# A change to a kernel

A Trainium2 kernel in raw Bass. Each change is traced through the code before it is run; then its result is given, and at the end why.

## The inputs

From the reference program:

~~~python
kernel_name = 'mk_xattn_ffn_d2_seqx_r4_1fb8e3'
~~~

The reference program's inputs, by name, type and shape:

~~~text
x: float32 [2, 1024, 256]
ctx_1024: float32 [2, 64, 256]
L0_xattn_Wq: float32 [256, 256]
L0_xattn_bq: float32 [256]
L0_xattn_Wk: float32 [256, 256]
L0_xattn_bk: float32 [256]
L0_xattn_Wv: float32 [256, 256]
L0_xattn_bv: float32 [256]
L0_xattn_Wo: float32 [256, 256]
L0_xattn_bo: float32 [256]
L0_ffn_ln1_g: float32 [256]
L0_ffn_ln1_b: float32 [256]
L0_ffn_Wqkv: float32 [256, 768]
L0_ffn_bqkv: float32 [768]
L0_ffn_Wo: float32 [256, 256]
L0_ffn_bo: float32 [256]
L0_ffn_ln2_g: float32 [256]
L0_ffn_ln2_b: float32 [256]
L0_ffn_gate_w: float32 [256, 8]
L0_ffn_W1: float32 [8, 256, 1024]
L0_ffn_b1: float32 [8, 1024]
L0_ffn_W2: float32 [8, 1024, 256]
L0_ffn_b2: float32 [8, 256]
L0_ffn_rW1: float32 [256, 1024]
L0_ffn_rb1: float32 [1024]
L0_ffn_rW2: float32 [1024, 256]
L0_ffn_rb2: float32 [256]
L0_ffn_coef_w: float32 [256, 2]
L0_ffn_coef_b: float32 [2]
L1_xattn_Wq: float32 [256, 256]
L1_xattn_bq: float32 [256]
L1_xattn_Wk: float32 [256, 256]
L1_xattn_bk: float32 [256]
L1_xattn_Wv: float32 [256, 256]
L1_xattn_bv: float32 [256]
L1_xattn_Wo: float32 [256, 256]
L1_xattn_bo: float32 [256]
L1_ffn_W1: float32 [4, 256, 1024]
L1_ffn_b1: float32 [4, 1024]
L1_ffn_W2: float32 [4, 1024, 256]
L1_ffn_b2: float32 [4, 256]
L1_ffn_Wu: float32 [256, 1]
L1_ffn_bu: float32 [1]
~~~

## The kernel

This version passes the check below. Parts that the changes do not touch are left out, as marked.

~~~python
from collections import namedtuple
from contextlib import ExitStack
import concourse.bass as bass
from concourse import mybir
ALU = mybir.AluOpType
# ... lines 6 to 11 stand in the diff
T = B * S
NT = T // P
NBLK = T // 512
KD = D // P
H, DH = 16, 16
CTX = 64
FF = 1024
KF = FF // P
E0, E0R, E1 = 8, 9, 4
EPS = 1e-5
SCALE = 0.25
# ... lines 23 to 28 stand in the diff
H_FREE = 4
QPART = (0, 0, 1, 0, 2, 1)
# ... lines 31 to 44 stand in the diff
    with ctx:
        def sb(name, shape, dt=F32):
            return ctx.enter_context(nc.sbuf_tensor(name, shape, dt))
        def sem(name):
            return ctx.enter_context(nc.semaphore(name))
        x = sb("x", [P, NT, D])
        xT = sb("xT", [P, KD, T])
        attn = xT[:, :, :].rearrange("p k t -> p (k t)").rearrange("p (t d) -> p t d", d=D)
# ... lines 53 to 60 stand in the diff
        BQ0, BK0, BQS, BKS, BQ1, BK1, G1, B1, G2, B2 = range(10)
        rows = sb("rows", [P, 6, D])
# ... lines 63 to 65 left out
        b1_0 = sb("b1_0", [P, E0R, KF])
# ... lines 67 to 71 left out
        first8 = sb("first8", [P, E0])
        stats = sb("stats", [P, NT, 6])
        mv = sb("mv", [P, NT, 2])
        std = sb("std", [P, NT])
        rstd = sb("rstd", [P, NT])
# ... lines 77 to 88 stand in the diff
            v = AR[:, off[0]:off[0] + n]
            off[0] += n
            assert off[0] <= ARENA, off[0]
            return v.bitcast(dt) if dt != F32 else v
        off[0] = 0
# ... lines 94 to 99 left out
        pbuf = at(3 * 1024).rearrange("p (n c) -> p n c", n=3)
        pT = at(2 * 8 * 512).rearrange("p (n h q) -> p n h q", n=2, h=8)
# ... lines 102 to 111 stand in the diff
        qstk, kstk = stk[:NSTK], stk[NSTK:]
        vones = at(NT * H // 2 * 48).rearrange("p (t h c) -> p t h c", t=NT, c=48)
# ... lines 114 to 116 left out
        mrow = at(32)
        rres = at(2 * 512).rearrange("p (n q) -> p n q", n=2)
# ... lines 119 to 133 stand in the diff
        load = sem("load")
        load2 = sem("load2")
        wload = sem("wload")
        const = sem("const")
# ... lines 138 to 141 left out
        F = [FSems(*[sem(f"f{n}_{name}") for name in F_SEMS]) for n in range(2)]
# ... lines 143 to 149 left out
        ones_ready = sem("ones_ready")
# ... lines 151 to 166 left out
        so_psum = sem("so_psum")
# ... lines 168 to 171 left out
        r_step = sem("r_step")
        r_exp = sem("r_exp")
        r_step1 = sem("r_step1")
# ... lines 175 to 184 stand in the diff
        @block.sync
        def _(sp):
            def ld(dst, src):
                sp.dma_start(dst, src).then_inc(load, 16)
# ... lines 189 to 195 left out
            ld(pair_mask[:, :], A["pair_mask"])
            for tile, name in ((wq, "Wq0"), (wk, "Wk0"), (wv, "Wv0"), (wo, "Wo0")):
# ... lines 198 to 215 stand in the diff
                    sp.wait_ge(av_done, 32 * (u - NSTK + 1))
                for parts, which, dst in ((QPART, 0, qstk), (KPART, 1, kstk)):
# ... lines 218 to 235 left out
            def experts(n, a1, a2, count):
                f = F[n]
                def one(e, par):
                    sp.wait_ge(f.o_psum, PAR_O + NT * (e - 1))
                    sp.dma_start(w1[:, par, :, :], a1[bass.ds(e, 1)].rearrange("a (k p) f -> p (a k) f", p=P))\
                        .then_inc((f.weights0, f.weights1)[par], 16)
                    sp.dma_start(w2[:, par, :, :], a2[bass.ds(e, 1)].rearrange("a (k p) f -> p (a k) f", p=P))\
                        .then_inc((f.weights0, f.weights1)[par], 16)
                with sp.Fori(0, count // 2) as pair:
                    one(pair * 2, 0)
# ... lines 246 to 254 stand in the diff
            experts(1, A["W1_1"], A["W2_1"], E1)
            sp.wait_ge(F[1].o_free, PAR_O + NT * E1)
            sp.dma_start(out.rearrange("(t p) d -> p t d", p=P), x[:, :, :]).then_inc(out_stored, 16)
            sp.wait_ge(out_stored, 16)
        @block.tensor
        def _(pe):
            mm = nc.tensor.matmul
            def turn_norm(n):
                s = LN[n]
                for t in range(NT):
                    pe.wait_ge(s.normed, t + 1)
                    if t >= 4:
                        pe.wait_ge(s.xt_ready, t - 3)
                    for k in range(KD):
                        last = nc.tensor.transpose(PS[:, t % 4, k * P:(k + 1) * P],
                                                   xn[:, t % 4, k * P:(k + 1) * P], ident[:, :])
                    last.then_inc(s.turned, 1)
            def cross(n):
                s = X[n]
# ... lines 274 to 291 stand in the diff
                        if m == 0:
                            pe.wait_ge(ln.xt_ready, 4 * blk + 4)
                        if i >= 2:
                            pe.wait_ge(s.q_ready, i - 1)
                        for k in range(KD):
# ... lines 297 to 304 stand in the diff
                    if t >= 2:
                        pe.wait_ge(s.s_shifted, t - 1)
# ... lines 307 to 344 left out
                for t in range(NT):
                    if t + 1 < NT:
                        scores(t + 1)
                    turn_p(t)
# ... lines 349 to 355 stand in the diff
                        for blk in range(NBLK):
                            i = (w * KD + m) * NBLK + blk
                            if i < 4:
                                pe.wait_ge(LN[1].xt_ready, 4 * blk + 4)
# ... lines 360 to 433 left out
                for t in range(NT + 1):
# ... lines 435 to 443 left out
                    if t >= 1:
# ... lines 445 to 451 left out
                        last.then_inc(so_psum, 1)
            def route(n):
# ... lines 454 to 460 stand in the diff
                    pe.wait_ge(X[1].x_done, NT)
                for t in range(NT):
                    for k in range(KD):
# ... lines 464 to 470 stand in the diff
                last.then_inc(F[n].ct_psum, 1)
                pe.wait_ge(F[n].ct_ready, 1)
                b2 = (b2_0, b2_1)[n]
                for t in range(NT):
# ... lines 475 to 482 stand in the diff
                    pe.wait_ge((s.weights0, s.weights1)[par], 32 + 16 * (e - par))
                    for tb in range(NBLK + 1):
# ... lines 485 to 513 left out
            cross(0)
            turn_norm(1)
# ... lines 516 to 533 stand in the diff
                    run(std[:, :], vtmp[:, :], ACT.Sqrt, bias=eps[:, :]).then_inc(s.std, 1)
                for t in range(NT):
                    act.wait_ge(s.turned, t + 1)
                    dst, src = xT[:, :, t * P:(t + 1) * P], PS[:, t % 4, 0:D].rearrange("p (k t) -> p k t", k=KD)
                    if gain is None:
                        run(dst, src, ACT.Copy).then_inc(s.xt_ready, 1)
                    else:
                        for k in range(KD):
                            last = run(dst[:, k, :], src[:, k, :], ACT.Identity, bias=cols[:, bias, k:k + 1],
                                       scale=cols[:, gain, k:k + 1])
                        last.then_inc(s.xt_ready, 1)
# ... lines 545 to 551 stand in the diff
                for i in range(KD * NBLK):
                    m, blk = divmod(i, NBLK)
                    act.wait_ge(s.q_psum, i + 1)
                    run(qT[:, m, blk * 512:(blk + 1) * 512], PS[:, 6 + i % 2, :], ACT.Identity,
                        bias=cols[:, bq, m:m + 1]).then_inc(s.q_ready, 1)
# ... lines 557 to 559 left out
                def evacuate(t):
                    blk, sub = divmod(t, 4)
                    act.wait_ge(s.pt_psum, t + 1)
                    if sub == 0 and blk >= 2:
                        act.wait_ge(s.av_ready, KD * (blk - 1))
                    run(pT[:, blk % 2, 0:4, sub * P:(sub + 1) * P],
                        PS[:, 4, :].rearrange("p (h q) -> p h q", h=4), ACT.Copy).then_inc(s.pt_act, 1)
# ... lines 567 to 571 left out
            def self_attention():
# ... lines 573 to 600 left out
                for t in range(NT):
                    act.wait_ge(a_turned, t + 1)
                    if t >= 4:
                        act.wait_ge(so_psum, t - 3)
                    run(aTs[:, t % 4, :, :], PS[:, t % 4, 0:D].rearrange("p (k q) -> p k q", k=KD), ACT.Copy)\
# ... lines 606 to 618 stand in the diff
            def experts(n, count):
                s = F[n]
                b1 = (b1_0, b1_1)[n]
                func = (ACT.Gelu, ACT.Relu)[n]
                def one(e):
                    for i in range(NBLK * KF):
                        tb, f = divmod(i, KF)
                        act.wait_ge(s.h_psum, 32 * e + i + 1)
                        if f == 0:
                            act.wait_ge(s.o_psum, PAR_O + 16 * e + 4 * (tb - 1))
                        run(hT[:, tb % 2, f, :], PS[:, i % 4, :], func,
# ... lines 630 to 635 stand in the diff
            for a in range(2):
                run(ctxT2[:, :, :, a, :], PS[:, 7, 0:D].rearrange("p (k b c) -> p k b c", k=KD, b=B), ACT.Copy)\
                    .then_inc(ctx_ready, 1)
            act.wait_ge(const, 1)
            evacuate_norm(0)
            cross(0)
# ... lines 642 to 654 stand in the diff
            v = nc.vector
            def norm(n, src, ready, before, at_least=None):
                s = LN[n]
                for t in range(NT):
                    dve.wait_ge(ready, before + (t + 1 if at_least is None else at_least))
# ... lines 660 to 666 stand in the diff
                scale, steps = rstd, 1
                if n == 1:
                    v.tensor_tensor(vtmp[:, :], mv[:, :, 1], rstd[:, :], ALU.mult).then_inc(s.rstd, 1)
                    dve.wait_ge(s.rstd, 2)
                    v.tensor_tensor(vtmp[:, :], vtmp[:, :], rstd[:, :], ALU.mult).then_inc(s.rstd, 1)
                    dve.wait_ge(s.std, 2)
                    v.reciprocal(rstd2[:, :], std[:, :]).then_inc(s.rstd, 1)
                    dve.wait_ge(s.rstd, 4)
                    v.tensor_tensor(rstd2[:, :], rstd2[:, :], rstd[:, :], ALU.mult).then_inc(s.rstd, 1)
                    dve.wait_ge(s.rstd, 5)
                    scale = rstd2
                for t in range(NT):
                    if t >= 4:
                        dve.wait_ge(s.turned, t - 3)
                    v.tensor_scalar(xn[:, t % 4, :], src[:, t, :], mv[:, t, 0:1], scale[:, t:t + 1],
                                    ALU.subtract, ALU.mult).then_inc(s.normed, 1)
            def cross(n):
                s = X[n]
                bv = (BV0, BV1)[n]
                dve.wait_ge(s.k_ready, 1)
                for b in range(B):
                    for m in range(KD):
# ... lines 689 to 703 stand in the diff
                    v.tensor_reduce(mx[:, t % 3, :], sc, AX_X, ALU.max).then_inc(s.max_ready, 1)
                    dve.wait_ge(s.max_ready, t + 1)
# ... lines 706 to 711 left out
                for t in range(NT):
                    blk, sub = divmod(t, 4)
# ... lines 714 to 822 left out
                def link(ins):
                    n[0] += 1
                    ins.then_inc(r_step, 1)
                    dve.wait_ge(r_step, n[0])
# ... lines 827 to 855 left out
            def route_steps():
                n = [0]
                def link(ins):
                    n[0] += 1
                    ins.then_inc(r_step1, 1)
                    dve.wait_ge(r_step1, n[0])
# ... lines 862 to 872 left out
                on = rt[6][:, 0:NT * E1].rearrange("p (t e) -> p t e", t=NT)
                link(v.tensor_tensor(w, tokens(rt[3]), steps(step_inv), ALU.mult))
# ... lines 875 to 883 stand in the diff
                s = F[n]
                c = (c0, c1)[n]
                def one(e):
                    for t in range(NT):
                        dve.wait_ge(s.o_psum, PAR_O + 16 * e + t + 1)
                        dve.wait_ge(s.o_free, PAR_O - 15 + 16 * e + t)
                        v.scalar_tensor_tensor(out=x[:, t, :], in0=PS[:, 4 + t % 4, 0:D],
                                               scalar=c[:, t, bass.ds(e, 1)], in1=x[:, t, :],
                                               op0=ALU.mult, op1=ALU.add).then_inc(s.o_free, 1)
                with dve.Fori(0, count) as e:
                    one(e)
            dve.wait_ge(load, 16 * 11)
            norm(0, x, load, 16 * 11, 0)
            cross(0)
# ... lines 898 to 909 stand in the diff
            second_biases(1)
            experts(1, E1)
        @block.gpsimd
# ... lines 913 to 918 stand in the diff
                g.memset(credit[:, 3 * n + 2:3 * n + 3], 0.0).then_inc(F[n].o_free, PAR_O)
            def bias(n, row):
                pool.wait_ge(LN[3 * n].normed, NT)
# ... lines 922 to 930 left out
            for c in range(4):
                pool.wait_ge(y_ready, 4 * c + 4)
                g.tensor_tensor(x2[:, 4 * c:4 * c + 4, :], x2[:, 4 * c:4 * c + 4, :],
# ... lines 934 to 939 stand in the diff
    f = {k: np.ascontiguousarray(v) for k, v in i.items()}
# ... lines 941 to 943 left out
    cols = ["L0_xattn_bq", "L0_xattn_bk", None, None, "L1_xattn_bq", "L1_xattn_bk", "L0_ffn_ln1_g", "L0_ffn_ln1_b",
            "L0_ffn_ln2_g", "L0_ffn_ln2_b"]
    bqkv = f["L0_ffn_bqkv"]
    a = {
# ... lines 948 to 961 left out
        "W2_0": np.concatenate([f["L0_ffn_W2"], f["L0_ffn_rW2"][None]]),
# ... lines 963 to 968 stand in the diff
        a[f"W{w}0"] = f[f"L0_xattn_W{w}"]
# ... lines 970 to 984 left out
~~~

## The check

Each version is built for the chip and then run in the instruction-level simulator with its race detector on. The run must end, and the outputs must be finite and agree with the reference within bounds. A version can fail by a data race, a semaphore race, a deadlock, NaN or inf, wrong values, a read of memory that it has not written, or a refusal by the build. The simulator fills memory that was never written with NaN and refuses most reads of bytes that still belong to an earlier tile. The race detector takes semaphore waits and drains, with what follows from them, as order. Queue order serves between TensorE's matmuls and transposes, except in the row-tile case below; on another engine it does not order a compute instruction's write after an earlier compute instruction's read, whatever the distance. It also counts as data races, when nothing orders them, two engines on one PSUM bank and 32-partition quadrant, reads included; two matmuls from different row tiles of one tiling mode into one bank and quadrant; and two Pool instructions in which different Q7 cores both read or both write the same 16 partitions, the cores being counted from each operand's start partition. A wait on an engine's compute instruction covers its earlier compute instructions. Most reads of SBUF or PSUM bytes last written under another tensor's name are refused, padding included.

## Change 1, to the kernel above

~~~diff
--- before.py
+++ after.py
@@ -6,6 +6,7 @@
 ACT = mybir.ActivationFunctionType
 F32 = mybir.dt.float32
 BF16 = mybir.dt.bfloat16
+U32 = mybir.dt.uint32
 AX_X = mybir.AxisListType.X
 P = 128
 B, S, D = 2, 1024, 256
@@ -23,6 +24,7 @@
 NG = H // 4
 NU = B * NG
 QT = S // P
+NSLOT = NT + E0 - 1
 NSTK = 3
 ARENA = 35456
 PAR_O = 20
@@ -31,14 +33,13 @@
 KPART = (0, 1, 0, 2, 0, 1)
 KS = 16 * len(QPART)
 KM = KS + 3
-LN_SEMS = ("stats", "mean_var", "std", "rstd", "normed", "turned", "xt_ready")
+LN_SEMS = ("stats", "std", "rstd", "normed", "turned", "xt_ready")
 LNSems = namedtuple("LNSems", LN_SEMS)
-X_SEMS = ("k_psum", "k_ready", "kbd_ready", "v_psum", "v_biased", "vbd_ready", "q_psum", "q_ready", "s_ready",
+X_SEMS = ("kv_psum", "k_ready", "kv_spread", "v_biased", "q_psum", "q_ready", "s_ready",
           "max_ready", "s_shifted", "p_ready", "pt_psum", "pt_act", "pt_dve", "av_ready", "recip_ready", "at_ready",
           "wo_ready", "x_biased", "x_done")
 XSems = namedtuple("XSems", X_SEMS)
-F_SEMS = ("weights0", "weights1", "h_psum", "h_done", "o_psum", "o_free", "ct_psum", "ct_ready", "b2_psum",
-          "b2_done")
+F_SEMS = ("weights0", "weights1", "h_psum", "h_done", "o_psum", "o_free", "ct_psum", "ct_ready", "b2_done")
 FSems = namedtuple("FSems", F_SEMS)
 def block_kernel(nc, A, out):
     ctx = ExitStack()
@@ -53,8 +54,10 @@
         ident = sb("ident", [P, P])
         head_mask = sb("head_mask", [P, 8])
         pair_mask = sb("pair_mask", [P, 32])
-        w_qkv = sb("w_qkv", [P, KD, 3 * D])
-        w_self_o = sb("w_self_o", [P, KD, D])
+        w_both = sb("w_both", [P, KD * 4 * D])
+        w_qkv = w_both[:, 0:KD * 3 * D].rearrange("p (k d) -> p k d", k=KD)
+        w_self_o = w_both[:, KD * 3 * D:].rearrange("p (k d) -> p k d", k=KD)
+        rw2 = w_both[:, :].rearrange("p (k d) -> p k d", k=KF)
         w_route = sb("w_route", [P, KD, E0 + 2])
         w_u = sb("w_u", [P, KD, 1])
         cols = sb("cols", [P, 12, KD])
@@ -77,12 +80,29 @@
         rstd2 = sb("rstd2", [P, NT])
         vtmp = sb("vtmp", [P, NT])
         eps = sb("eps", [P, 1])
-        credit = sb("credit", [P, 6])
-        ctxm = sb("ctxm", [P, D])
+        credit = sb("credit", [P, 9])
         ctxT = sb("ctxT", [P, KD, P])
         ctxT2 = sb("ctxT2", [P, KD, B, 2, CTX])
         c0 = sb("c0", [P, NT, E0R])
         c1 = sb("c1", [P, NT, E1])
+        rt = [sb(f"rt{n}", [P, NT * E0])[:, :] for n in range(8)]
+        before = sb("before", [P, P])
+        ones = sb("ones", [P, P])
+        tile_edges = sb("tile_edges", [P, NT])
+        slot_index = sb("slot_index", [P, NSLOT])
+        grow = sb("grow", [P, 2, NT, E0])
+        sizes = sb("sizes", [P, 8, E0])
+        fits = sb("fits", [P, NSLOT * E0])
+        eidf = sb("eidf", [P, NSLOT])
+        expert_of = sb("expert_of", [P, NSLOT], U32)
+        posf = sb("posf", [P, NT])
+        slot_of = sb("slot_of", [P, NT], U32)
+        zeros = sb("zeros", [P, D])
+        slot_x = sb("slot_x", [P, 2, D])
+        ctxm = slot_x[:, 0, :]
+        slot_xT = sb("slot_xT", [P, 2, KD, P])
+        slot_y = sb("slot_y", [P, 2, D])
+        slot_b1 = sb("slot_b1", [P, 2, KF])
         AR = sb("arena", [P, ARENA])
         off = [0]
         def at(n, dt=F32):
@@ -102,10 +122,11 @@
         rden = at(2 * 512).rearrange("p (n q) -> p n q", n=2)
         aT = at(2 * KD * 512).rearrange("p (n k q) -> p n k q", n=2, k=KD)
         cross_end = off[0]
-        off[0] = ARENA - 8 * D - 4 * D
+        WE = KD * FF
+        off[0] = 14 * WE + 4 * D
+        assert cross_end <= off[0]
+        xn = at(4 * D).rearrange("p (n d) -> p n d", n=4)
         wq, wk, wv, wo = (at(KD * D).rearrange("p (k d) -> p k d", k=KD) for _ in range(4))
-        xn = at(4 * D).rearrange("p (n d) -> p n d", n=4)
-        assert cross_end <= ARENA - 12 * D
         off[0] = 0
         split = [at(3 * KD * T // 2, BF16).rearrange("p (a k t) -> p a k t", a=3, k=KD) for _ in range(2)]
         stk = [at(4 * S // 2, BF16).rearrange("p (h t) -> p h t", h=4) for _ in range(2 * NSTK)]
@@ -119,15 +140,22 @@
         mres = at(P)
         msplit = at(3 * P // 2, BF16).rearrange("p (a q) -> p a q", a=3)
         rsum = at(2 * 16).rearrange("p (n a) -> p n a", n=2)
-        off[0] = 0
+        w1_all = AR[:, 0:E0 * WE].rearrange("p (e k f) -> p e k f", e=E0, k=KD)
+        w2_all = AR[:, E0 * WE:2 * E0 * WE].rearrange("p (e k d) -> p e k d", e=E0, k=KF)
+        off[0] = 12 * WE
         x2 = at(NT * D).rearrange("p (t d) -> p t d", t=NT)
         aTs = at(4 * KD * P).rearrange("p (n k q) -> p n k q", n=4, k=KD)
+        rhT = AR[:, 14 * WE:16 * WE].rearrange("p (n k t) -> p n k t", n=2, k=KF)
+        rw1 = AR[:, 16 * WE:17 * WE].rearrange("p (k f) -> p k f", k=KD)
+        slot_h = xT[:, :, :].rearrange("p k t -> p (k t)")[:, 0:2 * FF].rearrange("p (n f) -> p n f", n=2)
+        slot_hT = xT[:, :, :].rearrange("p k t -> p (k t)")[:, 2 * FF:4 * FF].rearrange("p (n k q) -> p n k q", n=2, k=KF)
+        gathered_y = AR[:, 0:NT * D].rearrange("p (t d) -> p t d", t=NT)
+        off[0] = NT * D
+        cT = at(T)
         w1 = at(2 * KD * FF).rearrange("p (n k f) -> p n k f", n=2, k=KD)
         w2 = at(2 * KF * D).rearrange("p (n k d) -> p n k d", n=2, k=KF)
         hT = at(2 * KF * 512).rearrange("p (n k t) -> p n k t", n=2, k=KF)
-        cT = at(T)
-        rt = [at(NT * E0) for _ in range(8)]
-        assert off[0] <= ARENA - 12 * D
+        assert off[0] <= 14 * WE
         def v_and_ones(t, h):
             return vones[:, t, h // 2, 16 * (h % 2):16 * (h % 2) + 32]
         PS = ctx.enter_context(nc.psum_tensor("PS", [P, 8, 512], F32))
@@ -175,10 +203,34 @@
         r_exp1 = sem("r_exp1")
         c_ready = [sem("c_ready0"), sem("c_ready1")]
         out_stored = sem("out_stored")
+        zeros_ready = sem("zeros_ready")
+        slots_zeroed = sem("slots_zeroed")
+        w_route_all = sem("w_route_all")
+        rank_psum = sem("rank_psum")
+        place_step = sem("place_step")
+        x2_normed = sem("x2_normed")
+        scattered = sem("scattered")
+        slot_loaded = [sem(f"slot_loaded{n}") for n in range(2)]
+        slot_turned = sem("slot_turned")
+        slot_xt = sem("slot_xt")
+        slot_h_psum = sem("slot_h_psum")
+        slot_h_copied = sem("slot_h_copied")
+        slot_ht_psum = sem("slot_ht_psum")
+        slot_b1_ready = sem("slot_b1_ready")
+        slot_gelu = sem("slot_gelu")
+        slot_y_psum = sem("slot_y_psum")
+        slot_y_copied = sem("slot_y_copied")
+        slot_stored = [sem(f"slot_stored{n}") for n in range(2)]
+        gathered = [sem(f"gathered{n}") for n in range(4)]
+        routed_done = sem("routed_done")
+        slots_in = nc.dram_tensor("slots_in", (NSLOT * P, D), F32, kind="Internal").ap()
+        slots_out = nc.dram_tensor("slots_out", (NSLOT * P, D), F32, kind="Internal").ap()
         NLOAD = [0]
+        LOAD2 = 16 * 16
         def jobs_after(u):
             return 65 * (min(u, NU - 2) + 2) + 2 * (u + 1)
         JOBS = jobs_after(NU - 1)
+        PLACED = 27
         block = ctx.enter_context(nc.Block())
         def w_of(name):
             return A[name].rearrange("(k p) f -> p k f", p=P)
@@ -198,18 +250,22 @@
                 ld(tile, w_of(name))
             assert NLOAD[0] == 16 * 11
             n2 = 0
-            for tile, name in ((w_qkv, "Wqkv"), (w_self_o, "WoS"), (w_route, "w_route")):
-                sp.dma_start(tile[:, :, :], w_of(name)).then_inc(load2, 16)
+            for tile, name in ((w_qkv, "Wqkv"), (w_self_o, "WoS"), (w_route[:, :, :], "w_route")):
+                sp.dma_start(tile, w_of(name)).then_inc(load2, 16)
                 n2 += 16
             for dst, src in ((w_u[:, :, 0], A["w_u"]), (coef_b[:, :], A["coef_b"].unsqueeze(0).broadcast_to([P, 2])),
                              (bu[:, :], A["bu"].unsqueeze(0).broadcast_to([P, 1])),
                              (b1_0[:, :, :], A["b1_0"]), (b1_1[:, :, :], A["b1_1"]),
                              (b2_0[:, :], A["b2_0"]), (b2_1[:, :], A["b2_1"]),
                              (step_inv[:, :], A["step_inv"]), (step_thr[:, :], A["step_thr"]),
-                             (first8[:, :], A["first8"])):
+                             (before[:, :], A["before"]), (tile_edges[:, :], A["tile_edges"]),
+                             (slot_index[:, :], A["slot_index"]), (first8[:, :], A["first8"])):
                 sp.dma_start(dst, src).then_inc(load2, 16)
                 n2 += 16
-            assert n2 == 16 * 13
+            assert n2 == LOAD2
+            sp.wait_ge(zeros_ready, 1)
+            sp.dma_start(slots_in.rearrange("(p j) d -> p j d", j=NSLOT), zeros[:, :].unsqueeze(1).broadcast_to([P, NSLOT, D]))\
+                .then_inc(slots_zeroed, 16)
             def stack_unit(u):
                 b, g = divmod(u, NG)
                 if u >= NSTK:
@@ -246,9 +302,39 @@
                     one(pair * 2 + 1, 1)
                 if count % 2:
                     one(count - 1, 0)
+            def routed_weights(e, which):
+                dst, src, k = ((w1_all, A["W1_0"], KD), (w2_all, A["W2_0"], KF))[which]
+                sp.dma_start(dst[:, e, :, :], src[e].rearrange("(k p) f -> p k f", p=P)).then_inc(w_route_all, 16)
             sp.wait_ge(ring_free, JOBS)
-            experts(0, A["W1_0"], A["W2_0"], E0R)
-            sp.wait_ge(F[0].o_free, PAR_O + NT * E0R)
+            sp.dma_start(rw1, A["W1_0"][E0].rearrange("(k p) f -> p k f", p=P)).then_inc(F[0].weights0, 16)
+            for e in range(E0):
+                routed_weights(e, 0)
+            for e in range(4):
+                routed_weights(e, 1)
+            sp.wait_ge(so_psum, NT)
+            sp.dma_start(rw2, A["W2_0"][E0].rearrange("(k p) f -> p k f", p=P)).then_inc(F[0].weights0, 16)
+            sp.wait_ge(scattered, 16 * NT)
+            routed_weights(4, 1)
+            routed_weights(5, 1)
+            def load_slots(j, par):
+                sp.wait_ge(slot_turned, j - 1)
+                sp.dma_start(slot_x[:, par, :], slots_in[bass.ds(j * P, P), :]).then_inc(slot_loaded[par], 16)
+            def store_slots(j, par):
+                sp.wait_ge(slot_y_copied, j + 3)
+                sp.dma_start(slots_out[bass.ds(j * P, P), :], slot_y[:, par, :]).then_inc(slot_stored[par], 16)
+            for j in range(2):
+                sp.dma_start(slot_x[:, j, :], slots_in[j * P:(j + 1) * P, :]).then_inc(slot_loaded[j], 16)
+            sp.wait_ge(F[0].o_free, PAR_O + NT)
+            routed_weights(6, 1)
+            routed_weights(7, 1)
+            with sp.Fori(0, (NSLOT - 3) // 2) as pair:
+                for par in range(2):
+                    load_slots(pair * 2 + 2 + par, par)
+                    store_slots(pair * 2 + par, par)
+            load_slots(NSLOT - 1, (NSLOT - 1) % 2)
+            for j in range(NSLOT - 3, NSLOT):
+                store_slots(j, j % 2)
+            sp.wait_ge(routed_done, NT)
             for tile, name in ((wq, "Wq1"), (wk, "Wk1"), (wv, "Wv1"), (wo, "Wo1")):
                 sp.dma_start(tile, w_of(name)).then_inc(wload, 16)
             sp.wait_ge(X[1].x_done, NT)
@@ -274,18 +360,18 @@
                 ln = (LN[0], LN[3])[n]
                 if n == 1:
                     pe.wait_ge(wload, 16 * 4)
-                    pe.wait_ge(F[0].o_free, PAR_O + NT * E0R)
+                    pe.wait_ge(routed_done, NT)
                 for m in range(KD):
                     for k in range(KD):
                         last = mm(PS[:, 4, m * P:(m + 1) * P], wk[:, k, m * P:(m + 1) * P], ctxT[:, k, :],
                                   start=(k == 0), stop=(k == KD - 1))
-                last.then_inc(s.k_psum, 1)
+                last.then_inc(s.kv_psum, 1)
                 for b in range(B):
                     for k in range(KD):
                         last = mm(PS[:, 5, b * D:(b + 1) * D],
                                   ctxT2[:, k, b, :, :].rearrange("p a c -> p (a c)"), wv[:, k, :],
                                   start=(k == 0), stop=(k == KD - 1))
-                last.then_inc(s.v_psum, 1)
+                last.then_inc(s.kv_psum, 1)
                 for m in range(KD):
                     for blk in range(NBLK):
                         i = m * NBLK + blk
@@ -297,8 +383,7 @@
                             last = mm(PS[:, 6 + i % 2, :], wq[:, k, m * P:(m + 1) * P],
                                       xT[:, k, blk * 512:(blk + 1) * 512], start=(k == 0), stop=(k == KD - 1))
                         last.then_inc(s.q_psum, 1)
-                pe.wait_ge(s.kbd_ready, B * KD)
-                pe.wait_ge(s.vbd_ready, B)
+                pe.wait_ge(s.kv_spread, B * KD + B)
                 pe.wait_ge(s.q_ready, KD * NBLK)
                 def scores(t):
                     b = t // QT
@@ -349,7 +434,7 @@
                     if t % 4 == 3:
                         weigh(t // 4)
             def self_attention():
-                pe.wait_ge(load2, 16 * 13)
+                pe.wait_ge(load2, LOAD2)
                 pe.wait_ge(X[0].x_done, NT)
                 for w in range(2):
                     for m in range(KD):
@@ -454,7 +539,7 @@
                 w, width = ((w_route, E0 + 2), (w_u, 1))[n]
                 ln = (LN[2], LN[4])[n]
                 pe.wait_ge(ln.xt_ready, NT)
-                pe.wait_ge(load2, 16 * 13)
+                pe.wait_ge(load2, LOAD2)
                 if n == 0:
                     pe.wait_ge(x2_ready, NT)
                 else:
@@ -464,7 +549,11 @@
                         last = mm(PS[:, 4, t * width:(t + 1) * width], xT[:, k, t * P:(t + 1) * P], w[:, k, :],
                                   start=(k == 0), stop=(k == KD - 1))
                 last.then_inc(r_psum, 1)
+            def second_biases(n):
                 pe.wait_ge(c_ready[n], 1)
+                if n == 0:
+                    pe.wait_ge(slot_gelu, NSLOT + 1)
+                    pe.wait_ge(slot_y_copied, NSLOT + 2)
                 e, c = ((E0R, c0), (E1, c1))[n]
                 for t in range(NT):
                     last = nc.tensor.transpose(PS[0:e, t // 4, (t % 4) * P:(t % 4 + 1) * P], c[:, t, :], ident[:, :])
@@ -475,8 +564,97 @@
                     if t >= 4:
                         pe.wait_ge(F[n].b2_done, t - 3)
                     mm(PS[:, 4 + t % 4, 0:D], cT[0:e, t * P:(t + 1) * P], b2[:, :], start=True, stop=True)\
-                        .then_inc(F[n].b2_psum, 1)
+                        .then_inc(F[n].ct_psum, 1)
                 pe.wait_ge(F[n].b2_done, NT)
+            def dense_expert():
+                s = F[0]
+                pe.wait_ge(s.weights0, 32)
+                for tb in range(9):
+                    if tb < 8:
+                        for f in range(KF):
+                            i = tb * KF + f
+                            if i >= 4:
+                                pe.wait_ge(s.h_done, H_FREE + i - 3)
+                            for k in range(KD):
+                                last = mm(PS[:, i % 4, 0:256], rw1[:, k, f * P:(f + 1) * P],
+                                          xT[:, k, tb * 256:(tb + 1) * 256], start=(k == 0), stop=(k == KD - 1))
+                            last.then_inc(s.h_psum, 1)
+                    if tb == 1:
+                        pe.wait_ge(r_step, 9)
+                        pe.wait_ge(zeros_ready, 2)
+                        mm(PS[:, 7, 0:P], before[:, :], rt[7], start=True, stop=True)
+                        mm(PS[:, 7, P:2 * P], ones[:, :], rt[7], start=True, stop=True).then_inc(rank_psum, 1)
+                    if tb >= 1:
+                        tp = tb - 1
+                        pe.wait_ge(s.h_done, H_FREE + KF * (tp + 1))
+                        for sub in range(2):
+                            i = tp * 2 + sub
+                            if i >= 2:
+                                pe.wait_ge(s.o_free, PAR_O + i - 1)
+                            for f in range(KF):
+                                last = mm(PS[:, 4 + i % 2, 0:D], rhT[:, tp % 2, f, sub * P:(sub + 1) * P], rw2[:, f, :],
+                                          start=(f == 0), stop=(f == KF - 1))
+                            last.then_inc(s.o_psum, 1)
+            def routed_experts():
+                def turn_x(j, par):
+                    pe.wait_ge(slot_loaded[par], 8 * (j - par) + 16)
+                    for k in range(KD):
+                        last = nc.tensor.transpose(PS[:, 6 + par, k * P:(k + 1) * P],
+                                                   slot_x[:, par, k * P:(k + 1) * P], ident[:, :])
+                    last.then_inc(slot_turned, 1)
+                def first(j, par):
+                    e = nc.tensor.value_load(expert_of[0:1, bass.ds(j, 1)], min_val=0, max_val=E0 - 1)
+                    pe.wait_ge(slot_xt, j + 1)
+                    pe.wait_ge(slot_h_copied, j + 1)
+                    for c in range(2):
+                        for k in range(KD):
+                            last = mm(PS[:, c, :], slot_xT[:, par, k, :],
+                                      w1_all[:, bass.ds(e, 1), k, c * 512:(c + 1) * 512].rearrange("p a f -> p (a f)"),
+                                      start=(k == 0), stop=(k == KD - 1))
+                    last.then_inc(slot_h_psum, 1)
+                def turn_h(j, par):
+                    pe.wait_ge(slot_h_copied, j + 2)
+                    pe.wait_ge(slot_gelu, j + 1)
+                    for f in range(KF):
+                        last = nc.tensor.transpose(PS[:, 2 + f // 4, (f % 4) * P:(f % 4 + 1) * P],
+                                                   slot_h[:, par, f * P:(f + 1) * P], ident[:, :])
+                    last.then_inc(slot_ht_psum, 1)
+                def second(j, par):
+                    e = nc.tensor.value_load(expert_of[0:1, bass.ds(j, 1)], min_val=0, max_val=E0 - 1)
+                    pe.wait_ge(slot_gelu, j + 2)
+                    pe.wait_ge(slot_y_copied, j + 1)
+                    for f in range(KF):
+                        last = mm(PS[:, 4 + par, 0:D], slot_hT[:, par, f, :],
+                                  w2_all[:, bass.ds(e, 1), f, :].rearrange("p a d -> p (a d)"),
+                                  start=(f == 0), stop=(f == KF - 1))
+                    last.then_inc(slot_y_psum, 1)
+                pe.wait_ge(place_step, PLACED)
+                pe.wait_ge(w_route_all, 16 * 2 * E0)
+                pe.wait_ge(F[0].o_free, PAR_O + NT)
+                turn_x(0, 0)
+                first(0, 0)
+                turn_x(1, 1)
+                first(1, 1)
+                turn_h(0, 0)
+                turn_x(2, 0)
+                first(2, 0)
+                turn_h(1, 1)
+                second(0, 0)
+                turn_x(3, 1)
+                def turn(i, par, more=True):
+                    first(i, par)
+                    turn_h(i - 1, 1 - par)
+                    second(i - 2, par)
+                    if more:
+                        turn_x(i + 1, 1 - par)
+                with pe.Fori(0, (NSLOT - 5) // 2) as pair:
+                    turn(pair * 2 + 3, 1)
+                    turn(pair * 2 + 4, 0)
+                turn(NSLOT - 2, 1)
+                turn(NSLOT - 1, 0, more=False)
+                turn_h(NSLOT - 1, 0)
+                second(NSLOT - 2, 1)
+                second(NSLOT - 1, 0)
             def experts(n, count):
                 s = F[n]
                 def one(e, par):
@@ -516,18 +694,21 @@
             self_attention()
             turn_norm(2)
             route(0)
-            experts(0, E0R)
+            dense_expert()
+            routed_experts()
+            second_biases(0)
             turn_norm(3)
             cross(1)
             turn_norm(4)
             route(1)
+            second_biases(1)
             experts(1, E1)
         @block.scalar
         def _(act):
             run = nc.scalar.activation
             def evacuate_norm(n, gain=None, bias=None):
                 s = LN[n]
-                act.wait_ge(s.mean_var, NT)
+                act.wait_ge(s.stats, 2 * NT)
                 run(std[:, :], mv[:, :, 1], ACT.Sqrt, bias=eps[:, :]).then_inc(s.std, 1)
                 if n == 1:
                     act.wait_ge(s.rstd, 3)
@@ -545,7 +726,7 @@
             def cross(n):
                 s = X[n]
                 bq, bk = ((BQ0, BK0), (BQ1, BK1))[n]
-                act.wait_ge(s.k_psum, 1)
+                act.wait_ge(s.kv_psum, 1)
                 for m in range(KD):
                     last = run(kT[:, m, :], PS[:, 4, m * P:(m + 1) * P], ACT.Identity, bias=cols[:, bk, m:m + 1])
                 last.then_inc(s.k_ready, 1)
@@ -606,13 +787,14 @@
                         .then_inc(a_ready, 1)
             def route(n):
                 if n == 0:
-                    act.wait_ge(r_step, 3)
+                    act.wait_ge(r_step, 2)
                     run(rt[2], rt[1], ACT.Exp).then_inc(r_exp, 1)
-                    act.wait_ge(r_step, 6)
+                    act.wait_ge(r_step, 5)
                     run(rt[4][:, 0:2 * NT], rt[3][:, 0:2 * NT], ACT.Exp).then_inc(r_exp, 1)
                 else:
                     act.wait_ge(r_step1, 1)
                     run(rt[1][:, 0:NT], rt[0][:, 0:NT], ACT.Exp, scale=-1.0).then_inc(r_exp1, 1)
+            def turned_weights(n):
                 e = (E0R, E1)[n]
                 act.wait_ge(F[n].ct_psum, 1)
                 run(cT[0:e, :], PS[0:e, 0:4, :].rearrange("p a q -> p (a q)"), ACT.Copy).then_inc(F[n].ct_ready, 1)
@@ -630,6 +812,39 @@
                             bias=b1[:, e, f:f + 1]).then_inc(s.h_done, 1)
                 for e in range(count):
                     one(e)
+            def dense_expert():
+                s = F[0]
+                for i in range(8 * KF):
+                    tb, f = divmod(i, KF)
+                    act.wait_ge(s.h_psum, i + 1)
+                    if f == 0 and tb >= 2:
+                        act.wait_ge(s.o_psum, PAR_O + 2 * (tb - 1))
+                    run(rhT[:, tb % 2, f, :], PS[:, i % 4, 0:256], ACT.Gelu, bias=b1_0[:, E0, f:f + 1])\
+                        .then_inc(s.h_done, 1)
+            def routed_experts():
+                def evacuate(j):
+                    act.wait_ge(slot_turned, j + 1)
+                    if j >= 2:
+                        act.wait_ge(slot_h_psum, j - 1)
+                    for k in range(KD):
+                        last = run(slot_xT[:, j % 2, k, :], PS[:, 6 + j % 2, k * P:(k + 1) * P], ACT.Identity,
+                                   bias=cols[:, B2, k:k + 1], scale=cols[:, G2, k:k + 1])
+                    last.then_inc(slot_xt, 1)
+                def gelu(j):
+                    act.wait_ge(slot_ht_psum, j + 1)
+                    act.wait_ge(slot_b1_ready, j + 1)
+                    if j >= 2:
+                        act.wait_ge(slot_y_psum, j - 1)
+                    for f in range(KF):
+                        last = run(slot_hT[:, j % 2, f, :], PS[:, 2 + f // 4, (f % 4) * P:(f % 4 + 1) * P], ACT.Gelu,
+                                   bias=slot_b1[:, j % 2, f:f + 1])
+                    last.then_inc(slot_gelu, 1)
+                evacuate(0)
+                evacuate(1)
+                for i in range(1, NSLOT + 1):
+                    gelu(i - 1)
+                    if i + 1 < NSLOT:
+                        evacuate(i + 1)
             act.wait_ge(load, 16 * 11)
             act.wait_ge(ctx_turned, 1)
             run(ctxT[:, :, :], PS[:, 7, 0:D].rearrange("p (k c) -> p k c", k=KD), ACT.Copy).then_inc(ctx_ready, 1)
@@ -642,13 +857,16 @@
             evacuate_norm(1, G1, B1)
             self_attention()
             evacuate_norm(2, G2, B2)
-            act.wait_ge(load2, 16 * 13)
+            act.wait_ge(load2, LOAD2)
             route(0)
-            experts(0, E0R)
+            dense_expert()
+            routed_experts()
+            turned_weights(0)
             evacuate_norm(3)
             cross(1)
             evacuate_norm(4)
             route(1)
+            turned_weights(1)
             experts(1, E1)
         @block.vector
         def _(dve):
@@ -660,7 +878,7 @@
                     v.bn_stats(stats[:, t, :], src[:, t, :]).then_inc(s.stats, 1)
                 dve.wait_ge(s.stats, NT)
                 for t in range(NT):
-                    v.bn_aggr(mv[:, t, :], stats[:, t, :]).then_inc(s.mean_var, 1)
+                    v.bn_aggr(mv[:, t, :], stats[:, t, :]).then_inc(s.stats, 1)
                 dve.wait_ge(s.std, 1)
                 v.reciprocal(rstd[:, :], std[:, :]).then_inc(s.rstd, 1)
                 dve.wait_ge(s.rstd, 1)
@@ -689,15 +907,15 @@
                         v.tensor_tensor(kbd[:, b, m, :].rearrange("p (h c) -> p h c", h=8),
                                         kT[:, m, b * CTX:(b + 1) * CTX].unsqueeze(1).broadcast_to([P, 8, CTX]),
                                         head_mask[:, :].unsqueeze(2).broadcast_to([P, 8, CTX]), ALU.mult)\
-                            .then_inc(s.kbd_ready, 1)
-                dve.wait_ge(s.v_psum, 1)
+                            .then_inc(s.kv_spread, 1)
+                dve.wait_ge(s.kv_psum, 2)
                 v.tensor_tensor(vb, PS[:, 5, :].rearrange("p (b d) -> p b d", b=B),
                                 rows[:, bv, :].unsqueeze(1).broadcast_to([P, B, D]), ALU.add).then_inc(s.v_biased, 1)
                 dve.wait_ge(s.v_biased, 1)
                 for b in range(B):
                     v.tensor_tensor(vbd[:, b, :, :], vb[:, b, :].rearrange("p (h c) -> p h c", h=8),
                                     pair_mask[:, :].unsqueeze(1).broadcast_to([P, 8, 32]), ALU.mult)\
-                        .then_inc(s.vbd_ready, 1)
+                        .then_inc(s.kv_spread, 1)
                 def shift(t):
                     dve.wait_ge(s.s_ready, t + 1)
                     sc = PS[:, 2 * (t % 2):2 * (t % 2) + 2, :].rearrange("p m (h c) -> p (m h) c", c=CTX)
@@ -875,9 +1093,91 @@
                 link(v.tensor_tensor(on, tokens(rt[4]), steps(step_thr), ALU.is_gt))
                 v.tensor_tensor(c1[:, :, :], w, on, ALU.mult).then_inc(c_ready[1], 1)
                 dve.wait_ge(c_ready[1], 1)
+            def place_tokens():
+                n = [0]
+                def link(ins):
+                    n[0] += 1
+                    ins.then_inc(place_step, 1)
+                    dve.wait_ge(place_step, n[0])
+                def by_tile(a):
+                    return a.rearrange("p (t e) -> p t e", t=NT)
+                dve.wait_ge(rank_psum, 1)
+                rank, total, hot = by_tile(PS[:, 7, 0:P]), by_tile(PS[:, 7, P:2 * P]), by_tile(rt[7])
+                link(v.tensor_copy(grow[:, 0], total))
+                a = 0
+                for far in (1, 2, 4, 8):
+                    link(v.tensor_tensor(grow[:, 1 - a, far:, :], grow[:, a, far:, :], grow[:, a, :NT - far, :], ALU.add))
+                    link(v.tensor_copy(grow[:, 1 - a, :far, :], grow[:, a, :far, :]))
+                    a = 1 - a
+                link(v.tensor_tensor(grow[:, 1], grow[:, 0], total, ALU.subtract))
+                count = grow[:, 0, NT - 1, :]
+                need = fits[:, 0:E0 * NT].rearrange("p (e i) -> p e i", e=E0)
+                link(v.tensor_tensor(need, count.unsqueeze(2).broadcast_to([P, E0, NT]),
+                                     tile_edges[:, :].unsqueeze(1).broadcast_to([P, E0, NT]), ALU.is_gt))
+                link(v.tensor_reduce(sizes[:, 0, :], need, AX_X, ALU.add))
+                for m, far in enumerate((1, 2, 4)):
+                    link(v.tensor_tensor(sizes[:, m + 1, far:], sizes[:, m, far:], sizes[:, m, :E0 - far], ALU.add))
+                    link(v.tensor_copy(sizes[:, m + 1, :far], sizes[:, m, :far]))
+                ends = sizes[:, 3, :]
+                link(v.tensor_tensor(sizes[:, 4, :], ends, sizes[:, 0, :], ALU.subtract))
+                link(v.scalar_tensor_tensor(out=grow[:, 0], in0=sizes[:, 4, :].unsqueeze(1).broadcast_to([P, NT, E0]),
+                                            scalar=float(P), in1=grow[:, 1], op0=ALU.mult, op1=ALU.add))
+                link(v.tensor_tensor(grow[:, 1], grow[:, 0], rank, ALU.add))
+                link(v.tensor_tensor(grow[:, 0], grow[:, 1], hot, ALU.mult))
+                link(v.tensor_reduce(posf[:, :], grow[:, 0], AX_X, ALU.add))
+                over = fits[:, :].rearrange("p (j e) -> p j e", j=NSLOT)
+                link(v.tensor_tensor(over, ends.unsqueeze(1).broadcast_to([P, NSLOT, E0]),
+                                     slot_index[:, :].unsqueeze(2).broadcast_to([P, NSLOT, E0]), ALU.is_le))
+                link(v.tensor_reduce(eidf[:, :], over, AX_X, ALU.add))
+                link(v.tensor_scalar(expert_of[:, :], eidf[:, :], float(E0 - 1), None, ALU.min))
+                link(v.tensor_copy(slot_of[:, :], posf[:, :]))
+                assert n[0] == PLACED, n[0]
+            def dense_combine():
+                s = F[0]
+                for t in range(NT):
+                    dve.wait_ge(s.o_psum, PAR_O + t + 1)
+                    v.scalar_tensor_tensor(out=x[:, t, :], in0=PS[:, 4 + t % 2, 0:D], scalar=c0[:, t, E0:E0 + 1],
+                                           in1=x[:, t, :], op0=ALU.mult, op1=ALU.add).then_inc(s.o_free, 1)
+                dve.wait_ge(s.o_free, PAR_O + NT)
+            def routed_experts():
+                def hidden(j, par):
+                    if not isinstance(j, int) or j >= 2:
+                        dve.wait_ge(slot_ht_psum, j - 1)
+                        dve.wait_ge(slot_gelu, j)
+                    e = nc.vector.value_load(expert_of[0:1, bass.ds(j, 1)], min_val=0, max_val=E0 - 1)
+                    v.tensor_copy(slot_b1[:, par, :], b1_0[:, bass.ds(e, 1), :].rearrange("p a f -> p (a f)"))\
+                        .then_inc(slot_b1_ready, 1)
+                    dve.wait_ge(slot_h_psum, j + 1)
+                    v.tensor_copy(slot_h[:, par, :], PS[:, 0:2, :].rearrange("p a f -> p (a f)"))\
+                        .then_inc(slot_h_copied, 1)
+                def output(j, par):
+                    if not isinstance(j, int) or j >= 2:
+                        dve.wait_ge(slot_stored[par], 8 * (j - par))
+                    dve.wait_ge(slot_y_psum, j + 1)
+                    v.tensor_copy(slot_y[:, par, :], PS[:, 4 + par, 0:D]).then_inc(slot_y_copied, 1)
+                hidden(0, 0)
+                hidden(1, 1)
+                hidden(2, 0)
+                output(0, 0)
+                hidden(3, 1)
+                output(1, 1)
+                with dve.Fori(0, (NSLOT - 5) // 2) as pair:
+                    hidden(pair * 2 + 4, 0)
+                    output(pair * 2 + 2, 0)
+                    hidden(pair * 2 + 5, 1)
+                    output(pair * 2 + 3, 1)
+                hidden(NSLOT - 1, 0)
+                for j in range(NSLOT - 3, NSLOT):
+                    output(j, j % 2)
+            def routed_combine():
+                for t in range(NT):
+                    dve.wait_ge(gathered[t // 4], 64)
+                    v.scalar_tensor_tensor(out=x[:, t, :], in0=gathered_y[:, t, :],
+                                           scalar=rt[0][:, 7 * NT + t:7 * NT + t + 1], in1=x[:, t, :],
+                                           op0=ALU.mult, op1=ALU.add).then_inc(routed_done, 1)
             def second_biases(n):
                 for t in range(NT):
-                    dve.wait_ge(F[n].b2_psum, t + 1)
+                    dve.wait_ge(F[n].ct_psum, t + 2)
                     v.tensor_tensor(x[:, t, :], x[:, t, :], PS[:, 4 + t % 4, 0:D], ALU.add).then_inc(F[n].b2_done, 1)
                 dve.wait_ge(F[n].b2_done, NT)
             def experts(n, count):
@@ -898,12 +1198,18 @@
             norm(1, x, X[0].x_done, 0)
             self_attention()
             norm(2, x2, x2_ready, 0)
-            dve.wait_ge(load2, 16 * 13)
+            dve.wait_ge(load2, LOAD2)
             route_experts()
             dve.wait_ge(x_joined, 1)
+            for t in range(NT):
+                v.tensor_scalar(x2[:, t, :], x2[:, t, :], mv[:, t, 0:1], rstd[:, t:t + 1],
+                                ALU.subtract, ALU.mult).then_inc(x2_normed, 1)
+            place_tokens()
+            dense_combine()
+            routed_experts()
             second_biases(0)
-            experts(0, E0R)
-            norm(3, x, F[0].o_free, PAR_O + NT * E0)
+            routed_combine()
+            norm(3, x, routed_done, 0)
             cross(1)
             norm(4, x, X[1].x_done, 0)
             route_steps()
@@ -913,6 +1219,13 @@
         def _(pool):
             g = nc.gpsimd
             g.memset(eps[:, :], EPS).then_inc(const, 1)
+            pool.wait_ge(const, 1)
+            g.memset(zeros[:, :], 0.0).then_inc(zeros_ready, 1)
+            pool.wait_ge(zeros_ready, 1)
+            g.memset(ones[:, :], 1.0).then_inc(zeros_ready, 1)
+            g.memset(credit[:, 6:7], 0.0).then_inc(slot_h_copied, 1)
+            g.memset(credit[:, 7:8], 0.0).then_inc(slot_gelu, 1)
+            g.memset(credit[:, 8:9], 0.0).then_inc(slot_y_copied, 2)
             for n in range(2):
                 g.memset(credit[:, 3 * n:3 * n + 1], 0.0).then_inc(F[n].h_done, H_FREE)
                 g.memset(credit[:, 3 * n + 1:3 * n + 2], 0.0).then_inc(F[n].o_psum, PAR_O)
@@ -934,6 +1247,19 @@
                                 rows[:, BOS, :].unsqueeze(1).broadcast_to([P, 4, D]), ALU.add).then_inc(y_biased, 1)
             pool.wait_ge(x2_ready, NT)
             g.tensor_tensor(x[:, :, :], x[:, :, :], x2, ALU.add).then_inc(x_joined, 1)
+            pool.wait_ge(slots_zeroed, 16)
+            pool.wait_ge(x2_normed, NT)
+            pool.wait_ge(place_step, PLACED)
+            for t in range(NT):
+                g.indirect_dma_start(slots_in, bass.IndirectOffsetOnAxis(ap=slot_of[:, t:t + 1], axis=0),
+                                     x2[:, t, :], None).then_inc(scattered, 16)
+            pool.wait_ge(slot_y_psum, NSLOT)
+            pool.wait_ge(slot_stored[0], 16 * (NSLOT + 1) // 2)
+            pool.wait_ge(slot_stored[1], 16 * (NSLOT // 2))
+            for t in range(NT):
+                g.indirect_dma_start(gathered_y[:, t, :], None, slots_out,
+                                     bass.IndirectOffsetOnAxis(ap=slot_of[:, t:t + 1], axis=0))\
+                    .then_inc(gathered[t // 4], 16)
             bias(1, BO1)
 def lay_out(i):
     import numpy as np
@@ -963,6 +1289,9 @@
         "W1_1": f["L1_ffn_W1"], "W2_1": f["L1_ffn_W2"],
         "step_inv": (1.0 / (step + 1)).astype(np.float32),
         "step_thr": np.where(step == 0, -1, step).astype(np.float32),
+        "before": (p[:, None] < p[None, :]).astype(np.float32),
+        "tile_edges": np.broadcast_to(P * np.arange(NT, dtype=np.float32), (P, NT)),
+        "slot_index": np.broadcast_to(np.arange(NSLOT, dtype=np.float32), (P, NSLOT)),
         "first8": np.broadcast_to(E0 - np.arange(E0, dtype=np.float32), (P, E0)),
     }
     for w in "qkvo":
~~~

### Trace

1. Hunks in order.
- U32 is added and NSLOT = 16+8-1 = 23. LN `mean_var` folds into `stats`, `k_psum`/`v_psum` into `kv_psum`, `kbd_ready`/`vbd_ready` into `kv_spread`, and `b2_psum` into `ct_psum`.
- `w_both` holds w_qkv, w_self_o and later rw2. ctxm becomes slot_x[:,0]. rt leaves the arena, and routing and slot tensors are new.
- Arena: xn, wq..wo, x2, aTs, w1, w2, hT and cT move; w1_all, w2_all, rhT, rw1 and gathered_y are laid over it. slot_h and slot_hT sit on xT.
- New semaphores, DRAM slots_in/slots_out, LOAD2 = 256, PLACED = 27.
- SP: zero fill, routed weights, slot loads and stores. PE, ACT, DVE: dense expert, ranks, routed experts, combine. ACT: the `r_step` waits go from 3 and 6 to 2 and 5. Pool: zeros, ones, credits, scatter, gather. The host adds three constants.

2. Do the merged counters still mean what they did? DVE makes 16 bn_stats, waits 16, then 16 bn_aggr; ACT waits `2 * NT` = 32. PE increments kv_psum for K, then V; ACT waits 1, DVE waits 2. kv_spread gets 4+2 = 6 and PE waits `B * KD + B` = 6. ct_psum is 1 after the transposes, and DVE waits t+2 for bias matmul t. All agree.

3. SBUF space in bytes, small tensors padded to 32. x and xT 32768, arena 141824: 174592. Through w_both (8192), rows (6144), b1, b2 and norm tensors: about 193344. ctxT, ctxT2, c0, c1: 197248. rt 4096, before and ones 1024, grow 1024, sizes/fits and small ones about 1500, zeros 1024, slot_x, slot_xT and slot_y 6144, slot_b1 64: about 212100. The Trainium skill's SBUF page leaves about 208 KiB. It fits by under 1 KiB, with a few small shapes left out.

4. Arena, WE = 2048. w1_all 0..16384, w2_all 16384..32768, x2 24576..28672, aTs 28672..29696, xn 29696..30720, wq..wo 30720..32768, rhT 28672..32768, rw1 32768..34816, within 35456. Experts 4 and 5 of w2_all cover x2 and load after `sp.wait_ge(scattered, 16 * NT)`. Experts 6 and 7 cover rhT and load after o_free 36, the end of the dense expert. split and stk end at 12288+12288 = 24576, exactly where the early weights end.

5. vones occupies 24576..30720, so xn now covers its tail. Is the ones part written before norm(1) finishes with xn? Its writer and waits are in left-out lines; the printed lines do not decide it. Likewise rw1 loads after `ring_free` reaches JOBS over the self-attention tail, whose last readers are left out. Both stay as risks. aTs over vones follows a_turned, which PE reaches after its attention reads.

6. ACT waits `r_step, 2` before reading rt[1], while the DVE route lines are unchanged and left out. If rt[1] is the third link's output this is a race; if the second's, the old wait was one too many. The same holds for 5 against rt[3]. PE's `r_step, 9` for rt[7] would suit max, subtract, three for the coefficients and four for the one-hot, but that sequence is not printed.

7. Dense expert. Eight blocks of 256. At i=4 PE waits h_done 5, one ACT evacuation. ACT at tb=2 waits o_psum 22, the two outputs of block 0; at tb=7, 32. Outputs alternate banks 4 and 5: at i=2 PE waits o_free 21, at i=15, 34. Does bank 4 still hold logits? PE has waited r_step 9 before its first output. rw2 overwrites w_both after so_psum 16, and `weights0` is awaited at 32.

8. Placement. Rank is `before`.T @ hot, hence the exclusive rank in a tile. Scans by 1, 2, 4, 8 return a to 0. need counts edges below the count, giving its ceiling over 128; the sum is at most floor(3064/128) = 23. Links: 1+8+1+1+1+6+1+1+1+1+1+1+1+1+1 = 27. Every dependent DVE pair has a wait, and no instruction takes two PSUM inputs. DVE overwrites x2 after x_joined and after the route links, covering norm(2)'s reads.

9. Scatter. slots_in is zeroed first (`slots_zeroed` 16), x2_normed reaches 16, place_step 27; token positions are distinct, as the DMA page demands. SP loads after all 256 increments have landed. slot_x[:,0] was ctxm under the same tensor name, long dead.

10. PE first trips: turn_x(0) waits loaded 16, first(0) waits h_copied 1 (credit), first(1) waits 2. turn_h(0) waits h_copied 2 and gelu 1. second(0) waits gelu 2 and y_copied 1 (credit 2). turn_x(3) needs load 3, behind store(0), which needs y_copied 3: output(0) follows hidden(2), which needs first(2), already issued. No cycle. ACT evacuate(2) follows gelu(0), and PE has done turn_h(0).

11. Middle, i=11, par 1: first(11) waits xt 12, h_copied 12; turn_h(10,0) waits h_copied 12, gelu 11; second(9,1) waits gelu 11, y_copied 10, so output 7 has left bank 5. turn_x(12,0) waits loaded 8*12+16 = 112, seven loads. DVE hidden(11) waits ht_psum 10 and gelu 11, so slot_h and slot_b1 of slot 9 are free. output(9) waits stored[1] 64, four stores.

12. Last: PE loops cover 3..20, then 21, 22, and the tail does turn_h(22), second(21), second(22). DVE hidden 4..21 in nine pairs, then 22; outputs end 20, 21, 22. SP loads 2..21 and stores 0..19, then load 22 and stores 20..22. Pool awaits 12*16 = 192 and 11*16 = 176. Counts close.

13. Gather writes 0..4096 over w1_all after slot_y_psum 23, which covers PE's weight reads. Each `gathered` semaphore takes 4*16 = 64 and is awaited only in full. cT at 4096..6144 is written after ct_psum, past slot_gelu 24 and y_copied 25, so banks 0-5 are free. Then norm(3), the weight loads and PE cross(1) follow routed_done.

14. Are the dynamic operands legal? expert_of is uint32 on partition 0, complete at PLACED before PE's value_load and waited by DVE's own link. The register slice `w1_all[:, bass.ds(e, 1), k, ...]` is 512 columns, one bank.

15. Weighing: nothing in the printed lines fails. The riskiest new access is weights 6 and 7 landing on rhT, closed by `sp.wait_ge(F[0].o_free, PAR_O + NT)`. What could overturn this is a data race on left-out lines: the lowered r_step waits, or xn and rw1 over self-attention buffers. The forecast is a pass, with moderate confidence.

Verdict before the run: it passes the check (chance of passing: 60 in 100).

### Result

The version failed with a data race.

~~~text
RaceCondition: Single-core race (core 0)
WRITE(arena) without proper synchronization with prior op WRITE(arena) which is Pool instruction #19, but this WRITE is only synchronized with Pool instructions through #18.
Prior Instruction I-11529 :  PL Memset wait:S[x0_x_done]>=16 out=[dt.float32@arena_set+24592:[[35456, 128], [48, 128], [1, 16]]] mode=Const constant=1065353216  update:S[ones_ready]++1
Current Instruction I-9029 : DVE TensorScalarPtr wait:S[ln1_rstd]>=5 out=[dt.float32@arena_set+29696:[[35456, 128], [1, 256]]] in=[dt.float32@x_set:[[4096, 128], [1, 256]], dt.float32@mv_set:[[32, 128], [1, 1]], dt.float32@rstd2_set:[[16, 128], [1, 1]]] op0=AluOpType.subtract reverse0=False op1=AluOpType.mult reverse1=False apply_transpose=False is_tensor_scalar_addr=False is_scalar_tensor_tensor=False is_tensor_tensor_scan=False negate_second_output=False  update:S[ln1_normed]++1
~~~

## Trying a fix

Step 5 flagged this fault. Pool's memset at 24592 is the ones part of `vones`; DVE's write at 29696 is `xn`, from `off[0] = 14 * WE + 4 * D`. A wait alone would destroy ones, so `xn` needs other bytes, kept clear of the early-loaded `rw1`.

~~~diff
--- before.py
+++ after.py
@@ -124,8 +124,8 @@
         cross_end = off[0]
         WE = KD * FF
-        off[0] = 14 * WE + 4 * D
+        off[0] = ARENA - 12 * D
         assert cross_end <= off[0]
+        wq, wk, wv, wo = (at(KD * D).rearrange("p (k d) -> p k d", k=KD) for _ in range(4))
         xn = at(4 * D).rearrange("p (n d) -> p n d", n=4)
-        wq, wk, wv, wo = (at(KD * D).rearrange("p (k d) -> p k d", k=KD) for _ in range(4))
         off[0] = 0
         split = [at(3 * KD * T // 2, BF16).rearrange("p (a k t) -> p a k t", a=3, k=KD) for _ in range(2)]
@@ -146,6 +146,6 @@
         x2 = at(NT * D).rearrange("p (t d) -> p t d", t=NT)
         aTs = at(4 * KD * P).rearrange("p (n k q) -> p n k q", n=4, k=KD)
-        rhT = AR[:, 14 * WE:16 * WE].rearrange("p (n k t) -> p n k t", n=2, k=KF)
-        rw1 = AR[:, 16 * WE:17 * WE].rearrange("p (k f) -> p k f", k=KD)
+        rw1 = AR[:, 14 * WE:15 * WE].rearrange("p (k f) -> p k f", k=KD)
+        rhT = AR[:, 15 * WE:17 * WE].rearrange("p (n k t) -> p n k t", n=2, k=KF)
         slot_h = xT[:, :, :].rearrange("p k t -> p (k t)")[:, 0:2 * FF].rearrange("p (n f) -> p n f", n=2)
         slot_hT = xT[:, :, :].rearrange("p k t -> p (k t)")[:, 2 * FF:4 * FF].rearrange("p (n k q) -> p n k q", n=2, k=KF)
@@ -307,5 +307,4 @@
                 sp.dma_start(dst[:, e, :, :], src[e].rearrange("(k p) f -> p k f", p=P)).then_inc(w_route_all, 16)
             sp.wait_ge(ring_free, JOBS)
-            sp.dma_start(rw1, A["W1_0"][E0].rearrange("(k p) f -> p k f", p=P)).then_inc(F[0].weights0, 16)
             for e in range(E0):
                 routed_weights(e, 0)
@@ -313,4 +312,5 @@
                 routed_weights(e, 1)
             sp.wait_ge(so_psum, NT)
+            sp.dma_start(rw1, A["W1_0"][E0].rearrange("(k p) f -> p k f", p=P)).then_inc(F[0].weights0, 16)
             sp.dma_start(rw2, A["W2_0"][E0].rearrange("(k p) f -> p k f", p=P)).then_inc(F[0].weights0, 16)
             sp.wait_ge(scattered, 16 * NT)
~~~

`xn` returns to 34432..35456 and the projection weights to 32384..34432, as before the change. `rw1` at 28672..30720 misses `xn` and loads after the last `aTs` read; `rhT` at 30720..34816 is written only after the transposes. Both weight increments still total 32. The arena does not grow. The lowered `r_step` waits and the SBUF total of step 3 stay the main risks. Chance of passing: 71 in 100.

The patched version passed the check.

The run confirms that the new layout passes with the lowered `r_step` waits and within the SBUF space; it was not run on a chip. It cures the fault by giving `xn` bytes outside `vones`. The reason given before the run, that a wait alone would destroy the ones, holds only for a wait that puts the memset before the writes of `xn`; a wait that held the memset back until the last `turn_norm(1)` transpose would keep them (not run). It gives up the early load of `rw1`, which now waits for `so_psum`. No run tested the moves of `rw1` and `rhT` alone.

## Why change 1 failed

The lifetimes decide the case: bytes that must keep constants until attention cannot also hold the norm's scratch once the constants are set, and ordering the memset before the norm would still lose the ones. Before the change the separate address ranges protected both, with no wait between them.

A chip would be harmed too: engines are ordered only by semaphores, as the Trainium skill's architecture page says, and live data is lost unless the memset happens to land after the last `turn_norm(1)` transpose, or an unseen line rewrites the ones (not run).

The trace in hindsight. Step 5 reached the exact overlap, "vones occupies 24576..30720, so xn now covers its tail", then left it as an open risk, and step 15 wrote "nothing in the printed lines fails".

Its question was the right one, but it did not work out which time would suit both tenants: only a memset after the last `turn_norm(1)` transpose would, and no printed line gives that order. `v_and_ones` returns a 32-word window of a 48-word group that always takes in the middle 16 ones, so the ones must live until attention, while `norm(1)` fills `xn` just before it. The hunk removed the separation of the two ranges and added no wait with it.

Step 15 also named weights 6 and 7 over `rhT` as the riskiest access, though step 5 already held a worse one.

Of the other doubts, the lowered `r_step` waits stand in the patched version, which passes. Its `rw1` has other bytes and a later load, so that run does not settle the doubt of step 5 about the old place. The link count of 27 and the slot counters recount correctly.

To carry over. When a change moves a scratch buffer inside a hand-laid arena, list each phase's tenants of the new range. If the scratch is written while another tenant must keep constants set once, treat the overlap as a fault unless a printed line separates their lifetimes.
